# A change to a kernel

A Trainium2 kernel in raw Bass. Each change is traced through the code before it is run; then its result is given, and at the end why.

## The inputs

From the reference program:

~~~python
kernel_name = 'mk_seq_postln_d4_jaxref_r8_10c649'
~~~

The reference program's inputs, by name, type and shape:

~~~text
L0_attn_x: float32 [2, 512, 256]
L0_attn_wq: float32 [256, 256]
L0_attn_wk: float32 [256, 256]
L0_attn_wv: float32 [256, 256]
L0_attn_wu: float32 [256, 256]
L0_attn_wo: float32 [256, 256]
L0_ffn_Wg: float32 [8, 256, 256]
L0_ffn_Wu: float32 [8, 256, 256]
L0_ffn_Wd: float32 [8, 256, 256]
L0_ffn_Ga: float32 [2, 256, 64]
L0_ffn_Gb: float32 [2, 64, 256]
L0_ffn_Ua: float32 [2, 256, 64]
L0_ffn_Ub: float32 [2, 64, 256]
L0_ffn_Da: float32 [2, 256, 64]
L0_ffn_Db: float32 [2, 64, 256]
L0_ffn_Wr: float32 [256, 8]
L0_ffn_temperature: float32 [1]
L1_attn_w_q: float32 [256, 2048]
L1_attn_w_kv: float32 [256, 1024]
L1_attn_w_dense: float32 [2048, 256]
L1_ffn_wg: float32 [32, 256]
L1_ffn_w1: float32 [32, 256, 96]
L1_ffn_v1: float32 [32, 256, 96]
L1_ffn_w2: float32 [32, 96, 256]
L2_attn_W_kvD: float32 [64, 256]
L2_attn_W_qD: float32 [64, 256]
L2_attn_W_kU: float32 [128, 64]
L2_attn_W_vU: float32 [256, 64]
L2_attn_W_qU: float32 [128, 64]
L2_attn_W_rk: float32 [128, 256]
L2_attn_W_rq: float32 [128, 64]
L2_attn_W_o: float32 [256, 256]
L2_ffn_w_up_q: int32 [1024, 256]
L2_ffn_w_up_scale: float32 [1024, 4]
L2_ffn_b_up: float32 [1024]
L2_ffn_w_up_lora_a: float32 [256, 16]
L2_ffn_w_up_lora_b: float32 [16, 1024]
L2_ffn_w_down_q: int32 [256, 1024]
L2_ffn_w_down_scale: float32 [256, 16]
L2_ffn_b_down: float32 [256]
L2_ffn_w_down_lora_a: float32 [1024, 16]
L2_ffn_w_down_lora_b: float32 [16, 256]
L3_attn_Wq: float32 [256, 2048]
L3_attn_Wk: float32 [256, 2048]
L3_attn_Wv: float32 [256, 2048]
L3_attn_Wo: float32 [2048, 256]
L3_attn_lambda_q1: float32 [64]
L3_attn_lambda_k1: float32 [64]
L3_attn_lambda_q2: float32 [64]
L3_attn_lambda_k2: float32 [64]
L3_attn_gn_weight: float32 [2048]
L3_attn_gn_bias: float32 [2048]
L3_ffn_w1: float32 [704, 256]
L3_ffn_w2: float32 [704, 256]
L3_ffn_w3: float32 [256, 704]
~~~

## The kernel

This version passes the check below. Parts that the changes do not touch are left out, as marked.

~~~python
import math
from contextlib import ExitStack
import concourse.bass as bass
from concourse import mybir
P = 128
F32 = mybir.dt.float32
BF16 = mybir.dt.bfloat16
I32 = mybir.dt.int32
F32R = mybir.dt.float32r
ALU = mybir.AluOpType
ACT = mybir.ActivationFunctionType
AX = mybir.AxisListType
D = 256
NT = 8
T = NT * P
DC = D // P
BATCH = 2
SEQ = T // BATCH
HALF = 512
QT = SEQ // P
# ... lines 21 to 26 left out
    def __init__(self, sem, base=0):
        self.sem, self.base, self.n = sem, base, 0
# ... lines 29 to 51 left out
    def sb(self, name, shape, dt=F32):
        return self.stack.enter_context(self.nc.sbuf_tensor(f"{self.name}_{name}", shape, dt))
    def sem(self, name):
        return self.nc.alloc_semaphore(f"{self.name}_{name}")
# ... lines 56 to 61 left out
    for slot in range(2):
# ... lines 63 to 68 left out
        for slot in range(2):
            turn(n - 2 + slot, slot, False, True)
def finish_layer(nc, env, name, nk, hidden, w, out=None, exact_w=False, whole=True):
    bank, x_tok, x_feat = env.bank, env.x_tok, env.x_feat
    with Stage(nc, name) as st:
# ... lines 74 to 87 left out
        block = st.stack.enter_context(nc.Block())
        @block.tensor
        def _(pe):
# ... lines 91 to 98 left out
            def chunk(k, slot, first, last):
# ... lines 100 to 104 left out
                for t in range(NT):
# ... lines 106 to 108 left out
                    else:
                        mm = product(k, slot, t, start=first and slot == 0, stop=False)
                if not last:
                    mm.then_inc(used, 1)
            in_pairs(pe, nk, chunk)
            if out is None:
                for t in range(NT):
# ... lines 116 to 120 left out
                    for c in range(DC):
                        mm = nc.tensor.transpose(bank[2 * half + c][:, i * P:(i + 1) * P], x_tok[:, t, c * P:(c + 1) * P], env.ident[:])
                        if i == 3:
                            mm.then_inc(transposed, 1)
        @block.gpsimd
        def _(pool):
            def chunk(k, slot, first, last):
                pool.wait_ge(high_made, k * 2 + 2)
                if not first:
                    pool.wait_ge(used, k - 1)
                nc.gpsimd.tensor_tensor(w_lo[:, slot:slot + 1], w[:, ds(k), :], w_hi[:, slot:slot + 1].bitcast(F32),
                                        ALU.subtract).then_inc(w_split, 1)
            if not exact_w:
                in_pairs(pool, nk, chunk)
        @block.vector
        def _(dve):
            def chunk(k, slot, first, last):
# ... lines 138 to 160 left out
            if out is None:
                for j in range(4):
                    half, c = j // 2, j % 2
                    cols = slice(half * HALF, (half + 1) * HALF)
# ... lines 165 to 168 left out
        def _(act):
            def chunk(k, slot, first, last):
# ... lines 171 to 182 left out
            if out is None:
                for j in range(4):
                    half, c = j // 2, j % 2
                    cols = slice(half * HALF, (half + 1) * HALF)
                    act.wait_ge(transposed, j + 1)
                    if whole:
                        nc.scalar.activation(x_feat[:, c, cols], bank[j], ACT.Copy).then_inc(copied, 1)
                    nc.scalar.activation(env.x_hi[:, c, cols], bank[j], ACT.Copy).then_inc(copied, 1)
        @block.sync
        def _(sp):
            if out is not None:
                for t in range(NT):
                    if t < DVE_TILES:
                        sp.wait_ge(normed, t + 1)
                    else:
                        sp.wait_ge(normed_act, t - DVE_TILES + 1)
                    sp.dma_start(out[t * P:(t + 1) * P, :], x_tok[:, t, :]).then_inc(stored, 16)
                sp.wait_ge(stored, 16 * NT)
def linear_attention(nc, env):
    bank, x_tok, ident, src = env.bank, env.x_tok, env.ident, env.src
    HEADS, HD = 16, 16
    names = ["L0_attn_wq", "L0_attn_wk", "L0_attn_wv", "L0_attn_wu", "L0_attn_wo"]
    with Stage(nc, "linatt") as st:
# ... lines 206 to 219 left out
        with ExitStack() as inner:
# ... lines 221 to 248 left out
            def _(sp):
                sp.dma_start(x_tok[:], src["L0_attn_x"].rearrange("b (t p) d -> p (b t) d", p=P)).then_inc(x_loaded, 16)
                for i, n in enumerate(names):
                    sp.dma_start(w_nat[:, i], src[n].rearrange("(c p) d -> p c d", p=P)).then_inc(w_loaded[i // 2], 16)
            @block.gpsimd
            def _(pool):
                pool.dma_start(env.ident[:], src["const_ident"]).then_inc(const_loaded, 16)
                pool.dma_start(causal_f32[:], src["const_causal"]).then_inc(const_loaded, 16)
                pool.dma_start(env.head_mask[:], src["const_head_mask"]).then_inc(const_loaded, 16)
                nc.gpsimd.memset(env.eps[:], LN_EPS).then_inc(const_made, 1)
                pool.wait_ge(const_loaded, 48)
                nc.gpsimd.tensor_copy(env.identb[:], env.ident[:]).then_inc(const_made, 1)
                nc.gpsimd.tensor_copy(env.causal[:], causal_f32[:]).then_inc(const_made, 1)
            w_jobs = [(c, 2 * pair) for pair in range(2) for c in range(DC)]
            @block.tensor
            def _(pe):
# ... lines 265 to 274 left out
                for c, first in w_jobs:
                    pe.wait_ge(w_loaded[first // 2], 32)
# ... lines 277 to 340 left out
            def _(act):
# ... lines 342 to 356 left out
                for j in range(4):
                    m, half = j // 2, j % 2
                    act.wait_ge(q_made, j + 1)
                    nc.scalar.activation(q_feat[:, m, half * HALF:(half + 1) * HALF], bank[j % 2][:], ACT.Relu,
                                         scale=0.25).then_inc(q_read, 1)
# ... lines 362 to 368 left out
                nc.scalar.activation(norm[:], norm[:], ACT.Sqrt, scale=1.0 / HD).then_inc(rooted, 1)
# ... lines 370 to 375 left out
            def _(dve):
# ... lines 377 to 379 left out
                for job, (hi, lo, c, cols) in enumerate(parts):
                    dve.wait_ge(t_copied_act, job + 1)
                    nc.vector.tensor_tensor(lo[:, c, cols], bank[job % 4], hi[:, c, cols].bitcast(F32), ALU.subtract).then_inc(t_low_made, 1)
# ... lines 383 to 420 left out
class GatedExperts:
# ... lines 422 to 437 left out
    def chunk(self, q):
        return q // self.CH % 2, q % self.CH, q % 2
    def split_high(self, act, i, q):
        slot, m, cs = self.chunk(q)
# ... lines 442 to 447 left out
        slot, m, cs = self.chunk(q)
# ... lines 449 to 484 left out
    def tensor_program(self, pe, groups, selector, w_bcast, before_first):
        nc, env = self.nc, self.env
        def turn(i, first, last):
            for q in range(2 * self.CH):
                slot, m, cs = self.chunk(q)
                pe.wait_ge(self.w_split, i * (2 * self.CH) + (q + 1))
                def spread(half):
                    nc.tensor.matmul(env.psum[:, 3 * half + 2:3 * half + 3, :], selector(m),
                                     w_bcast[:, ds(i * 2 + slot), half * HALF:(half + 1) * HALF], start=True, stop=True).then_inc(self.wb_made, 1)
                for half in range(2):
                    cols = slice(half * HALF, (half + 1) * HALF)
# ... lines 496 to 499 left out
                    for k, made in ((0, self.gate_made), (1, self.up_made)):
                        for c in range(DC):
                            mm = product3(nc, env.bank[3 * half + k], (self.w_hi[:, cs, k, c], self.w_lo[:, cs, k, c]),
                                          (env.x_hi[:, c, cols], env.x_lo[:, c, cols]), start=c == 0, stop=c == DC - 1)
                        mm.then_inc(made, 1)
# ... lines 505 to 511 left out
def golden_experts(nc, env):
    bank, x_feat, ident, src = env.bank, env.x_feat, env.ident, env.src
# ... lines 514 to 517 left out
    with Stage(nc, "golden") as st:
# ... lines 519 to 521 left out
        before = st.sb("before", [P, E, E])
# ... lines 523 to 543 left out
        with ExitStack() as inner:
# ... lines 545 to 576 left out
            def _(pool):
                nc.gpsimd.memset(ones3[:], 1.0).then_inc(ones_made, 1)
# ... lines 579 to 618 left out
            def _(act):
                act.wait_ge(vec, 1)
                act.wait_ge(logits_made, 1)
                nc.scalar.activation(inh[:].rearrange("p t e -> p (t e)"), bank[6][:, 0:NT * E], ACT.Sigmoid,
                                     scale=inv_temp[:]).then_inc(inhibited, 1)
                act.wait_ge(vec, 3)
                nc.scalar.activation(near[:], dist[:], ACT.Exp, scale=-1 / 0.1).then_inc(measured, 1)
                nc.scalar.activation(fallback[:], dist[:], ACT.Exp, scale=-1 / 0.3).then_inc(measured, 1)
# ... lines 627 to 629 left out
                def read_rows():
                    for half in range(2):
                        act.wait_ge(rows_made, half + 1)
                        nc.scalar.activation(w_rows[:, half * HALF:(half + 1) * HALF],
                                             bank[6 + half][0:E * 3, :].bitcast(BF16)[:, 0:HALF], ACT.Copy).then_inc(rows_read, 1)
# ... lines 635 to 692 left out
        for kt, at in chunks:
# ... lines 694 to 697 left out
def grouped_attention(nc, env):
    bank, x_feat, src = env.bank, env.x_feat, env.src
    HEADS, GROUPS, HD = 16, 4, 128
# ... lines 701 to 703 left out
    SCALE = HD ** -0.5
    wq = src["L1_attn_w_q"].rearrange("(c p) e -> p c e", p=P)
    wkv = src["L1_attn_w_kv"].rearrange("(c p) e -> p c e", p=P)
    with Stage(nc, "gqa") as st:
# ... lines 708 to 715 left out
        k_feat = st.sb("k_feat", [P, T])
        v_tok = st.sb("v_tok", [P, NT, HD])
        probs = st.sb("probs", [P, 2, QT, SEQ])
        probs_t = st.sb("probs_t", [P, QT, SEQ])
# ... lines 720 to 723 left out
        with ExitStack() as inner:
# ... lines 725 to 729 left out
            t_made, t_read_act, t_read_dve = sem("t_made"), sem("t_read_act"), sem("t_read_dve")
            ctx_made, ctx_read = sem("ctx_made"), sem("ctx_read")
# ... lines 732 to 738 left out
            def _(sp):
                def load(g):
                    sp.dma_start(wq_g[:], wq[:, :, bass.ts(g, HPG * HD)]).then_inc(w_loaded, 16)
                    sp.dma_start(wk_g[:], wkv[:, :, bass.ts(g, HD)]).then_inc(w_loaded, 16)
                    sp.dma_start(wv_g[:], wkv[:, :, GROUPS * HD:][:, :, bass.ts(g, HD)]).then_inc(w_loaded, 16)
                load(0)
                sp.dma_start(w_dense[:], src["L1_attn_w_dense"].rearrange("(h p) n -> p h n", p=P)).then_inc(dense_loaded, 16)
                with sp.Fori(0, GROUPS - 1) as i:
                    sp.wait_ge(proj_made, i * JOBS + JOBS)
                    load(i + 1)
                sp.wait_ge(dense_loaded, 16)
            @block.gpsimd
            def _(pool):
                nc.gpsimd.memset(zeros[:], 0.0).then_inc(zeroed, 1)
                pool.wait_ge(zeroed, 1)
                def split(g):
                    pool.wait_ge(w_loaded, g * 48 + 48)
                    for i, (raw, hi) in enumerate(((wk_g, wk_hi), (wq_g, wq_hi))):
                        nc.gpsimd.tensor_tensor(hi[:], raw[:], zeros[:, :, 0:raw.shape[2]], ALU.add).then_inc(w_rounded, 1)
                    for i, (raw, hi, lo) in enumerate(((wk_g, wk_hi, wk_lo), (wq_g, wq_hi, wq_lo))):
                        pool.wait_ge(w_rounded, g * 2 + (i + 1))
                        nc.gpsimd.tensor_tensor(lo[:], raw[:], hi[:].bitcast(F32), ALU.subtract).then_inc(w_split, 1)
                split(0)
                with pool.Fori(1, GROUPS) as g:
                    pool.wait_ge(proj_made, g * JOBS)
                    split(g)
            @block.tensor
            def _(pe):
                def project(g, j):
                    kind, h, half = jobs[j]
                    cols = slice(half * HALF, (half + 1) * HALF)
# ... lines 770 to 793 left out
                def attend(g, u):
                    b = u % BATCH
                    pe.wait_ge(t_read_act, g * UNITS + (u + 1))
                    pe.wait_ge(t_read_dve, g * (2 * UNITS) + 2 * (u + 1))
# ... lines 798 to 802 left out
                    last.then_inc(ctx_made, 1)
# ... lines 804 to 822 left out
            def _(act):
                def read_projection(g, j):
                    kind, h, half = jobs[j]
                    cols = slice(half * HALF, (half + 1) * HALF)
# ... lines 827 to 840 left out
                def context(g, u):
                    h, b = u // BATCH, u % BATCH
                    act.wait_ge(ctx_made, g * UNITS + (u + 1))
                    nc.scalar.activation(ctx[:, bass.ds(g * HPG + h, 1), b * SEQ:(b + 1) * SEQ], bank[6][:].unsqueeze(1),
                                         ACT.Copy).then_inc(ctx_read, 1)
                with act.Fori(0, GROUPS) as g:
# ... lines 847 to 852 left out
                    for u in range(UNITS):
# ... lines 854 to 856 left out
                        nc.scalar.activation(probs_t[:, 0, :], bank[4][:], ACT.Copy).then_inc(t_read_act, 1)
# ... lines 858 to 861 left out
            def _(dve):
# ... lines 863 to 877 left out
                with dve.Fori(0, GROUPS) as g:
                    maxima(g, 0)
                    normalise(g, 0)
                    for u in range(UNITS):
# ... lines 882 to 884 left out
                        nc.vector.tensor_copy(probs_t[:, 1, 0:3 * P], bank[5][:, 0:3 * P]).then_inc(t_read_dve, 1)
                        dve.wait_ge(t_made, g * (3 * UNITS) + (3 * u + 3))
                        nc.vector.tensor_copy(probs_t[:, 2, 0:2 * P], bank[7][:, 0:2 * P])
                        nc.vector.tensor_copy(probs_t[:, 3, 0:P], bank[7][:, 2 * P:3 * P]).then_inc(t_read_dve, 1)
# ... lines 889 to 891 left out
def top8_experts(nc, env):
    bank, x_feat, ident, src = env.bank, env.x_feat, env.ident, env.src
# ... lines 894 to 899 left out
    with Stage(nc, "top8") as st:
        down_w = st.sb("down_w", [P, GROUPS * CH, D])
        hidden = st.sb("hidden", [P, GROUPS * CH, T])
        with Stage(nc, "top8_work") as work:
# ... lines 904 to 908 left out
            w_rows = work.sb("w_rows", [E * 3, T], BF16)
            w_bcast = work.sb("w_bcast", [ROWS, GROUPS, T], BF16)
# ... lines 911 to 965 left out
            def _(act):
                act.wait_ge(router_made, 1)
                nc.scalar.activation(router_t[:].rearrange("p c e -> p (c e)"), bank[7][:, 0:DC * E], ACT.Copy).then_inc(router_read, 1)
                for q in range(2):
                    ge.split_high(act, 0, q)
                act.wait_ge(vec, 2)
                nc.scalar.activation(score[:], score[:], ACT.Exp).then_inc(exped, 1)
                def read_rows():
                    for half in range(2):
                        act.wait_ge(rows_made, half + 1)
                        nc.scalar.activation(w_rows[:, half * HALF:(half + 1) * HALF],
                                             bank[6 + half][0:E * 3, :].bitcast(BF16)[:, 0:HALF], ACT.Copy).then_inc(rows_read, 1)
                ge.scalar_program(act, GROUPS, read_rows)
# ... lines 979 to 1008 left out
def latent_attention(nc, env):
    bank, x_feat, ident, src = env.bank, env.x_feat, env.ident, env.src
    HEADS, HD, L = 16, 16, 64
    PAD = 32
    HPC = P // PAD
    CHUNKS = HEADS // HPC
    PARTS = 4
    STACK = PARTS * HD
    PAIR = P // STACK
    PAIRS = HEADS // PAIR
    PUNITS = PAIR * BATCH
    UNITS = 2 * PUNITS
    SCALE = 1.0 / math.sqrt(HD)
    RAW = 768
    W = lambda n: src[f"L2_attn_W_{n}"]
    with Stage(nc, "mla") as st:
        wo_t = st.sb("wo_t", [P, CHUNKS, D])
        qk_parts = st.sb("qk_parts", [P, NT, 2, HEADS, PARTS, HD], F32R)
        v_pad = st.sb("v_pad", [P, NT, HEADS, PAD])
        ctx = st.sb("ctx", [P, CHUNKS, T])
        with Stage(nc, "mla_proj") as pr:
# ... lines 1030 to 1033 left out
            o_pad = pr.sb("o_pad", [P, DC, HEADS, PAD])
            down_t = pr.sb("down_t", [P, 2 * D])
            up_t = pr.sb("up_t", [P, 3 * P])
            latent = pr.sb("latent", [P, T])
# ... lines 1038 to 1049 left out
            def _(sp):
                for dst, dram in ((down_nat[0:L, :], W("kvD")), (down_nat[L:P, :], W("qD")),
                                  (up_nat[:, 0, 0:L], W("kU")), (up_nat[:, 0, L:P], W("qU")),
                                  (up_nat[:, 1:3, 0:L], W("vU").rearrange("(c p) l -> p c l", p=P)),
                                  (up_nat[:, 1, L:P], W("rq")), (up_nat[:, 2, L:P], W("rq")),
                                  (rk_nat[:], W("rk")), (o_nat[:], W("o").rearrange("(c p) d -> p c d", p=P))):
                    sp.dma_start(dst, dram).then_inc(w_loaded, 16)
                sp.dma_start(cos[:], src["const_cos"]).then_inc(table_loaded, 16)
                sp.dma_start(sin[:], src["const_sin"]).then_inc(table_loaded, 16)
            @block.tensor
            def _(pe):
# ... lines 1061 to 1069 left out
                for half in range(2):
                    for c in range(DC):
                        last = nc.tensor.matmul(bank[4 + half][:], down_t[:, c * P:(c + 1) * P],
                                                x_feat[:, c, half * HALF:(half + 1) * HALF], start=c == 0, stop=c == 1)
# ... lines 1074 to 1083 left out
                for t in range(NT):
# ... lines 1085 to 1087 left out
                    tok = slice(t * P, (t + 1) * P)
# ... lines 1089 to 1095 left out
            tiles = lambda half: slice(half * QT, (half + 1) * QT)
# ... lines 1097 to 1100 left out
            def _(act):
# ... lines 1102 to 1113 left out
                for half in range(2):
                    act.wait_ge(latent_made, half + 1)
                    nc.scalar.activation(latent[:, half * HALF:(half + 1) * HALF], bank[4 + half][:], ACT.Copy).then_inc(latent_read, 1)
# ... lines 1117 to 1132 left out
            def _(pool):
                nc.gpsimd.memset(o_pad[:], 0.0).then_inc(zeroed, 1)
                pool.wait_ge(zeroed, 1)
                pool.wait_ge(w_loaded, 9 * 16)
                nc.gpsimd.tensor_copy(o_pad[:].rearrange("p c h e -> p (c h) e")[:, :, 0:HD],
                                      o_nat[:].rearrange("p c (h e) -> p (c h) e", e=HD)).then_inc(o_padded, 1)
                nc.gpsimd.memset(v_pad[:], 0.0).then_inc(zeroed, 1)
                pool.wait_ge(zeroed, 2)
                for t in range(NT):
                    s = t % 2
                    pool.wait_ge(proj_read, 2 * t + 2)
                    nc.gpsimd.tensor_copy(v_pad[:, t, :, 0:HD], raw[:, s, P:3 * P].rearrange("p (h e) -> p h e", e=HD))
                    for z in range(2):
                        last = nc.gpsimd.tensor_copy(qk_tok[:, t, z, :, 0:HD // 2],
                                                     raw[:, s, z * 4 * P:z * 4 * P + P].rearrange("p (h e) -> p h e", e=HD // 2))
                    last.then_inc(placed, 1)
# ... lines 1149 to 1165 left out
                    nc.vector.tensor_tensor(part(half, 1), qk_tok[:, tiles(half)].rearrange("p t z h e -> p (t z h) e"),
                                            part(half, 0).bitcast(F32), ALU.subtract).then_inc(split_made, 1)
                    dve.wait_ge(split_made, half + 1)
                    nc.vector.tensor_copy(k_part(half, 3), k_part(half, 1).bitcast(F32))
                    nc.vector.tensor_copy(q_part(half, 2), q_part(half, 1).bitcast(F32))
# ... lines 1171 to 1183 stand in the diff
            t_made, t_read_act, t_read_dve = at.sem("t_made"), at.sem("t_read_act"), at.sem("t_read_dve")
            ctx_made, ctx_read = at.sem("ctx_made"), at.sem("ctx_read")
            block = at.stack.enter_context(nc.Block())
            FEAT_JOBS = {0: [(0, 7)], 1: [(1, 5), (2, 7)], 2: [(3, 7)], 3: []}
            place = lambda u: (u // PUNITS, u // PAIR % BATCH, u % PAIR)
            @block.sync
            def _(sp):
                def stage_v(m, slot):
                    sp.dma_start(v_pair[:, slot], v_pad[:].rearrange("p t h e -> p t (h e)")[:, :, bass.ts(m, PAIR * PAD)]).then_inc(v_staged[slot], 16)
                def stage_qk(m):
                    sp.dma_start(qk_pair[:].rearrange("p t z e -> p (t z) e"),
                                 qk_parts[:].bitcast(F32).rearrange("p t z h s e -> p (t z) (h s e)")[:, :, bass.ts(m, P)]).then_inc(qk_staged, 16)
                stage_qk(0)
                stage_v(0, 0)
                stage_v(1, 1)
                sp.wait_ge(feat_made, 4)
                stage_qk(1)
                with sp.Fori(0, PAIRS // 2 - 1) as i:
                    for slot in range(2):
                        sp.wait_ge(feat_made, i * 8 + (slot + 2) * 4)
# ... lines 1204 to 1209 stand in the diff
                    if k == 0:
                        pe.wait_ge(qk_staged, pair * 16 + 16)
                    z, half = k // 2, k % 2
                    for i in range(4):
                        last = nc.tensor.transpose(bank[b][:, i * P:(i + 1) * P], qk_pair[:, 4 * half + i, z, :], ident[:])
# ... lines 1215 to 1251 stand in the diff
                            for k, b in FEAT_JOBS[u % PUNITS]:
                                feature_job(pair + 1, (u // PUNITS + 1) % 2, k, b)
                                done = k + 1
                        pe.wait_ge(probs_ready, n + 1)
                        if done:
                            pe.wait_ge(feat_read, (pair + 1) * 4 + done)
# ... lines 1258 to 1260 left out
                pe.wait_ge(feat_read, 4)
# ... lines 1262 to 1264 left out
                    turn(i, False, False)
                turn(CHUNKS - 1, False, True)
                attend(CHUNKS * UNITS - 1, UNITS - 1, CHUNKS - 1)
            @block.scalar
# ... lines 1269 to 1277 stand in the diff
                        nc.scalar.activation(probs[:, u % 2, qt, 0:(qt + 1) * P], bank[qt][:, 0:(qt + 1) * P], ACT.Exp,
                                             bias=neg_max[:, u % 2, qt:qt + 1],
                                             accum_out=row_sum[:, u % 2, qt:qt + 1]).then_inc(exped, 1)
                def context(chunk, p, b):
                    rows = slice(p * PAIR * PAD, (p + 1) * PAIR * PAD)
                    act.wait_ge(ctx_made, chunk * (2 * BATCH) + (p * BATCH + b + 1))
                    nc.scalar.activation(ctx[rows, ds(chunk), b * SEQ:(b + 1) * SEQ], bank[6][rows].unsqueeze(1),
                                         ACT.Copy).then_inc(ctx_read, 1)
                def turn(i, first, last):
                    for u in range(UNITS):
                        n = i * UNITS + u
                        pair = i * 2 + u // PUNITS
                        if not (last and u >= PUNITS):
                            for k, b in FEAT_JOBS[u % PUNITS]:
                                read_features(pair + 1, (u // PUNITS + 1) % 2, k, b)
# ... lines 1293 to 1302 stand in the diff
                turn(0, True, False)
                with act.Fori(1, CHUNKS - 1) as i:
                    turn(i, False, False)
                turn(CHUNKS - 1, False, True)
                context(CHUNKS - 1, 1, BATCH - 1)
            @block.vector
            def _(dve):
# ... lines 1310 to 1321 left out
                        tile = probs[:, s, qt, 0:(qt + 1) * P]
                        last = nc.vector.tensor_scalar(tile, tile, inv_sum[:, s, qt:qt + 1], None, ALU.mult)
                    last.then_inc(probs_ready, 1)
                def turn(i, first, last):
                    for u in range(UNITS):
# ... lines 1327 to 1337 stand in the diff
                normalise(0, 0)
                turn(0, True, False)
                with dve.Fori(1, CHUNKS - 1) as i:
                    turn(i, False, False)
                turn(CHUNKS - 1, False, True)
        finish_layer(nc, env, "fin4", CHUNKS, ctx, wo_t, out=env.out if env.last == 5 else None, whole=False)
def four_bit_ffn(nc, env):
    bank, x_tok, ident, src = env.bank, env.x_tok, env.ident, env.src
    H, R, BLOCK = 1024, 16, 64
    HC = H // P
    W = lambda n: src[f"L2_ffn_{n}"]
    with Stage(nc, "q4") as st:
        up_hi, up_lo = (st.sb(f"up_{n}", [P, DC, H], F32R) for n in ("hi", "lo"))
        down_t = st.sb("down_t", [P, HC, D])
        hidden = st.sb("hidden", [P, HC, T])
# ... lines 1353 to 1367 left out
        with ExitStack() as inner:
# ... lines 1369 to 1376 left out
            def _(sp):
                sp.dma_start(up_q[:], W("w_up_q").rearrange("(c p) d -> p c d", p=P)).then_inc(up_loaded, 16)
                sp.dma_start(up_scale[:], W("w_up_scale").rearrange("(c p) k -> p c k", p=P)).then_inc(up_loaded, 16)
                for dst, dram in ((up_a[:], W("w_up_lora_a").rearrange("(c p) r -> p c r", p=P)), (up_b[:], W("w_up_lora_b")),
                                  (down_a[:], W("w_down_lora_a").rearrange("(c p) r -> p c r", p=P)), (down_b[:], W("w_down_lora_b")),
                                  (b_rows[:], W("b_up").rearrange("(c p) -> c p", p=P)), (b_down[:], W("b_down").partition_broadcast(P))):
                    sp.dma_start(dst, dram).then_inc(small_loaded, 16)
                sp.dma_start(down_q[:], W("w_down_q").rearrange("(c p) h -> p c h", p=P)).then_inc(down_loaded, 16)
                sp.dma_start(down_scale[:], W("w_down_scale").rearrange("(c p) k -> p c k", p=P)).then_inc(down_loaded, 16)
            @block.gpsimd
            def _(pool):
                pool.wait_ge(small_loaded, 6 * 16)
                nc.gpsimd.tensor_tensor(x_tok[:], x_tok[:], b_down[:].unsqueeze(1).to_broadcast([P, NT, D]), ALU.add).then_inc(biased, 1)
            @block.vector
            def _(dve):
                for i, (loaded, q, nat, scale, blocks) in enumerate(((up_loaded, up_q, up_nat, up_scale, HC * D // BLOCK),
                                                                     (down_loaded, down_q, down_nat, down_scale, DC * H // BLOCK))):
                    flat = lambda a: a[:].rearrange("p c d -> p (c d)")
                    dve.wait_ge(loaded, 32)
                    nc.vector.tensor_scalar(flat(nat), flat(q), 7.5, None, ALU.subtract).then_inc(centred, 1)
                    dve.wait_ge(centred, i + 1)
                    whole = flat(nat).rearrange("p (k e) -> p k e", e=BLOCK)
                    nc.vector.tensor_tensor(whole, whole, flat(scale).unsqueeze(2).to_broadcast([P, blocks, BLOCK]),
                                            ALU.mult).then_inc(dequantised, 1)
                for j in range(4):
                    dve.wait_ge(w_read, j + 1)
                    part = (slice(None), j // 2, slice((j % 2) * 512, (j % 2 + 1) * 512))
                    nc.vector.tensor_tensor(up_lo[part], bank[j][:], up_hi[part].bitcast(F32), ALU.subtract).then_inc(up_split, 1)
            @block.tensor
            def _(pe):
# ... lines 1407 to 1424 left out
                for j in range(4):
                    pe.wait_ge(up_split, j + 1)
                    for i in range(2):
                        hc, cols = 2 * j + i, bank[j][:, i * D:(i + 1) * D]
                        nc.tensor.matmul(cols, down_at[:, hc * P:(hc + 1) * P], down_b[:], start=True, stop=False)
                        for c in range(DC):
                            last = nc.tensor.matmul(cols[:, c * P:(c + 1) * P], down_nat[:, c, hc * P:(hc + 1) * P],
                                                    ident[:], start=False, stop=c == DC - 1)
                    last.then_inc(w_made, 1)
                for j in range(2 * HC):
# ... lines 1435 to 1437 left out
                    for c in range(DC):
                        unit, cols = slice(hc * P, (hc + 1) * P), slice(half * HALF, (half + 1) * HALF)
                        last = product3(nc, bank[4 + j % 4][:], (up_hi[:, c, unit], up_lo[:, c, unit]),
                                        (env.x_hi[:, c, cols], env.x_lo[:, c, cols]), start=c == 0, stop=c == 1)
                    last.then_inc(hidden_made, 1)
            @block.scalar
            def _(act):
# ... lines 1445 to 1456 left out
                for j in range(2 * HC):
                    hc, half = j // 2, j % 2
                    act.wait_ge(hidden_made, j + 1)
                    nc.scalar.activation(hidden[:, hc, half * HALF:(half + 1) * HALF], bank[4 + j % 4][:], ACT.Relu,
                                         bias=b_up[:, hc:hc + 1]).then_inc(hidden_read, 1)
        finish_layer(nc, env, "fin5", HC, hidden, down_t, out=env.out if env.last == 6 else None)
def differential_attention(nc, env):
    bank, psum, x_feat, ident, src = env.bank, env.psum, env.x_feat, env.ident, env.src
    HEADS, DH = 16, 64
    HD = 2 * DH
    LAMBDA_INIT = 0.8
    SCALE = 1.0 / math.sqrt(DH)
# ... lines 1469 to 1472 left out
    with Stage(nc, "diff") as st:
# ... lines 1474 to 1478 left out
        with Stage(nc, "diff_att") as at:
            lam_in = at.sb("lam_in", [P, 4, DH])
            lam_prod = at.sb("lam_prod", [P, 2, DH])
            lam_dot = at.sb("lam_dot", [P, 2])
            neg_lam = at.sb("neg_lam", [P, 1])
            w = at.sb("w", [P, 2, 3, DC, HD])
            w_hi, w_lo = (at.sb(f"w_{n}", [P, 2, 2, DC, HD], F32R) for n in ("hi", "lo"))
            zeros = at.sb("zeros", [P, 2, DC, HD])
            q_both = [at.sb(f"q{m}_both", [P, T], F32R) for m in (1, 2)]
            k_twice = [at.sb(f"k{m}_twice", [P, T], F32R) for m in (1, 2)]
            k_low = at.sb("k_low", [P, T], F32R)
            v_tok = at.sb("v_tok", [P, 2, NT, HD])
            probs = at.sb("probs", [P, QT, 2, SEQ])
            mixed = at.sb("mixed", [P, 2, QT, SEQ])
            mixed_t = at.sb("mixed_t", [P, 2, QT, SEQ])
            neg_max = at.sb("neg_max", [P, QT, 2])
            row_sum = at.sb("row_sum", [P, QT, 2])
            inv_sum = at.sb("inv_sum", [P, TURN, QT, 2])
            ratio = at.sb("ratio", [P, QT])
            sem = at.sem
# ... lines 1499 to 1507 left out
            ctx_made, ctx_read, stats_made = sem("ctx_made"), sem("ctx_read"), sem("stats_made")
            block = at.stack.enter_context(nc.Block())
            high = [slice(0, DH), slice(DH, P)]
            other = [slice(DH, P), slice(0, DH)]
            @block.sync
            def _(sp):
                def load(h, slot):
                    for j, n in enumerate("kqv"):
                        sp.dma_start(w[:, slot, j], dram[n][:, :, bass.ts(h, HD)]).then_inc(w_loaded[slot], 16)
                load(0, 0)
                load(1, 1)
                for i, n in enumerate(("q1", "k1", "q2", "k2")):
                    sp.dma_start(lam_in[:, i], src[f"L3_attn_lambda_{n}"].partition_broadcast(P)).then_inc(lam_loaded, 16)
                sp.dma_start(gn_rows[:, 0], src["L3_attn_gn_weight"].rearrange("(h p) -> h p", p=P)).then_inc(gn_loaded, 16)
                sp.dma_start(gn_rows[:, 1], src["L3_attn_gn_bias"].rearrange("(h p) -> h p", p=P)).then_inc(gn_loaded, 16)
                with sp.Fori(0, PAIRS - 1) as i:
                    for slot in range(2):
                        sp.wait_ge(proj_made, i * (4 * PROJ) + (slot + 1) * 2 * PROJ)
                        load(i * 2 + (slot + 2), slot)
                sp.wait_ge(gn_loaded, 32)
            @block.gpsimd
            def _(pool):
                def split(head, slot, loaded):
                    pool.wait_ge(w_loaded[slot], loaded)
                    nc.gpsimd.tensor_tensor(w_hi[:, slot], w[:, slot, 0:2], zeros[:], ALU.add).then_inc(w_rounded, 1)
                    pool.wait_ge(w_rounded, head + 1)
                    nc.gpsimd.tensor_tensor(w_lo[:, slot], w[:, slot, 0:2], w_hi[:, slot].bitcast(F32),
                                            ALU.subtract).then_inc(w_split, 1)
                nc.gpsimd.memset(zeros[:], 0.0).then_inc(zeroed, 1)
                pool.wait_ge(zeroed, 1)
                for slot in range(2):
                    split(slot, slot, 48)
                with pool.Fori(0, PAIRS - 1) as i:
                    for slot in range(2):
                        pool.wait_ge(proj_made, i * (4 * PROJ) + (slot + 1) * 2 * PROJ)
                        split(i * 2 + (slot + 2), slot, i * 48 + 96)
            @block.tensor
            def _(pe):
                def project(unit, u, j):
                    slot, half = (u // 2) % 2, u % 2
                    cols = slice(half * HALF, (half + 1) * HALF)
                    if j == 0 and (not isinstance(unit, int) or unit):
                        pe.wait_ge(q_low_made, unit)
                    elif j == 1:
                        pe.wait_ge(k_low_made, unit + 1)
                    elif j == 2:
                        pe.wait_ge(v_read, unit + 1)
                    if j != 1:
                        for c in range(DC):
                            last = product3(nc, bank[7], (w_hi[:, slot, j // 2, c], w_lo[:, slot, j // 2, c]),
                                            (env.x_hi[:, c, cols], env.x_lo[:, c, cols]), start=c == 0, stop=c == DC - 1)
# ... lines 1559 to 1565 left out
                def score_pair(unit, b, qt):
# ... lines 1567 to 1571 left out
                    if qt >= 2 or not isinstance(unit, int) or unit:
                        pe.wait_ge(exped, n - 1)
                    queries = slice(b * SEQ + qt * P, b * SEQ + (qt + 1) * P)
                    keys = slice(b * SEQ, (b + 1) * SEQ)
# ... lines 1576 to 1580 left out
                def transpose_chunk(unit, u, kt):
                    if kt >= 2 or not isinstance(unit, int) or unit:
                        pe.wait_ge(t_read, unit * QT + (kt - 1))
                    for qt in range(QT):
                        last = nc.tensor.transpose(bank[4 + kt % 2][:, qt * P:(qt + 1) * P],
                                                   mixed[:, u % 2, qt, kt * P:(kt + 1) * P], ident[:])
                    last.then_inc(t_made, 1)
                def context(unit, u, qts):
                    slot, b = u // 2, u % 2
                    if qts[0] == 0:
                        pe.wait_ge(v_read, unit + 1)
                        pe.wait_ge(t_read, unit * QT + QT)
                        if not isinstance(unit, int) or unit:
                            pe.wait_ge(ctx_read, unit)
                    for qt in qts:
                        for kt in range(QT):
                            last = nc.tensor.matmul(bank[6][:, qt * P:(qt + 1) * P], mixed_t[:, u % 2, kt, qt * P:(qt + 1) * P],
                                                    v_tok[:, slot, b * QT + kt, :], start=kt == 0, stop=kt == QT - 1)
                    if qts[-1] == QT - 1:
                        last.then_inc(ctx_made, 1)
                def turn(i, first, last):
# ... lines 1602 to 1651 left out
            def _(act):
                def k_high(unit, u):
                    cols = slice(u % 2 * HALF, (u % 2 + 1) * HALF)
# ... lines 1655 to 1658 left out
                def k_copy(unit, u):
                    cols = slice(u % 2 * HALF, (u % 2 + 1) * HALF)
# ... lines 1661 to 1664 left out
                def q_high(unit, u):
                    cols = slice(u % 2 * HALF, (u % 2 + 1) * HALF)
# ... lines 1667 to 1684 left out
                def copy_transposed(unit, u, kt):
                    act.wait_ge(t_made, unit * QT + (kt + 1))
                    nc.scalar.activation(mixed_t[:, u % 2, kt, :], bank[4 + kt % 2], ACT.Copy).then_inc(t_read, 1)
# ... lines 1688 to 1727 left out
            def _(dve):
                def k_lower(unit, u):
                    cols = slice(u % 2 * HALF, (u % 2 + 1) * HALF)
# ... lines 1731 to 1735 left out
                def q_lower(unit, u):
                    cols = slice(u % 2 * HALF, (u % 2 + 1) * HALF)
# ... lines 1738 to 1757 left out
                def read_context(unit, u, head):
                    b = u % 2
                    dve.wait_ge(ctx_made, unit + 1)
# ... lines 1761 to 1813 left out
        with Stage(nc, "diff_norm") as no:
# ... lines 1815 to 1822 left out
            feat_made, feat_read, wo_loaded = no.sem("feat_made"), no.sem("feat_read"), no.sem("wo_loaded")
            block = no.block()
            @block.sync
            def _(sp):
                sp.dma_start(wo[:], src["L3_attn_Wo"].rearrange("(h p) n -> p h n", p=P)).then_inc(wo_loaded, 16)
                sp.wait_ge(wo_loaded, 16)
# ... lines 1829 to 1849 left out
            def _(pe):
                for i in range(2):
                    last = nc.tensor.transpose(bank[7][:, i * HEADS:(i + 1) * HEADS], gn_rows[:, i, :], ident[0:HEADS, 0:HEADS])
                last.then_inc(gn_made, 1)
                for h in range(HEADS):
                    pe.wait_ge(normed, h + 1)
                    for half in range(2):
                        n = 2 * h + half
                        if half:
                            pe.wait_ge(normed_act, h + 1)
                        if n >= 4:
                            pe.wait_ge(feat_read, n - 3)
                        for k in range(4):
                            last = nc.tensor.transpose(bank[n % 4][:, k * P:(k + 1) * P], ctx_tok[:, 4 * half + k, h, :], ident[:])
                        last.then_inc(feat_made, 1)
            @block.scalar
            def _(act):
# ... lines 1867 to 1869 left out
                nc.scalar.activation(gn[:].rearrange("p i h -> p (i h)"), bank[7][:, 0:2 * HEADS], ACT.Copy,
                                     scale=1.0 - LAMBDA_INIT).then_inc(gn_read, 1)
                act.wait_ge(gn_read, 1)
                act.wait_ge(vec, 9)
                def normalise(h):
                    for t in ACT_TILES:
                        n = h * NT + t
                        last = nc.scalar.activation(ctx_tok[:, t, h, :], ctx_tok[:, t, h, :], ACT.Identity,
                                                    scale=var[:, n:n + 1], bias=spread[:, n:n + 1])
# ... lines 1879 to 1881 left out
                for n in range(2 * HEADS):
# ... lines 1883 to 1886 left out
                    nc.scalar.activation(feat[:, h, half * HALF:(half + 1) * HALF], bank[n % 4], ACT.Identity,
                                         scale=gn[:, 0, h:h + 1], bias=gn[:, 1, h:h + 1]).then_inc(feat_read, 1)
            no.close_block()
            finish_layer(nc, env, "fin6", HEADS, feat, wo, out=env.out if env.last == 7 else None, whole=False)
def ternary_ffn(nc, env):
    bank, ident, src = env.bank, env.ident, env.src
    H, EPS = 704, 1e-8
    HC = -(-H // P)
    LAST = H - (HC - 1) * P
    rows = lambda c: P if c < HC - 1 else LAST
    with Stage(nc, "tern") as st:
# ... lines 1898 to 1906 left out
        with ExitStack() as inner:
# ... lines 1908 to 1916 left out
            def _(sp):
                for i in range(2):
                    w = src[f"L3_ffn_w{i + 1}"]
                    sp.dma_start(w_nat[i][:, 0:HC - 1, :], w[0:(HC - 1) * P, :].rearrange("(c p) d -> p c d", p=P)).then_inc(w_loaded[i], 16)
                    sp.dma_start(w_nat[i][0:LAST, HC - 1, :], w[(HC - 1) * P:H, :]).then_inc(w_loaded[i], 16)
                sp.dma_start(w_nat[2][:], src["L3_ffn_w3"].rearrange("(c p) h -> p c h", p=P)).then_inc(w_loaded[2], 16)
            @block.gpsimd
            def _(pool):
                nc.gpsimd.memset(ones[:], 1.0).then_inc(filled, 1)
# ... lines 1926 to 1999 left out
            def _(act):
# ... lines 2001 to 2019 left out
                for j in range(2 * HC):
# ... lines 2021 to 2028 left out
                    nc.scalar.activation(gate[0:r, s, :], bank[4 + 2 * s][0:r, :], ACT.Sigmoid, scale=-1.0).then_inc(gated, 1)
        finish_layer(nc, env, "fin7", HC, hidden, w3_t, out=env.out if env.last == 8 else None, exact_w=True)
def program(nc, src, out, last=8):
    env = Env()
    env.golden = (1.0 / math.e, 0.5 - math.log(4.0 / 3.0), 0.5)
    env.src, env.out, env.last = src, out.rearrange("b s d -> (b s) d"), last
    with ExitStack() as keep:
        sb = lambda n, shape, dt=F32: keep.enter_context(nc.sbuf_tensor(n, shape, dt))
# ... lines 2037 to 2046 left out
        env.bank = [env.psum[:, i, :] for i in range(8)]
# ... lines 2048 to 2052 left out
LAST = 8
# ... lines 2054 to 2084 left out
~~~

## The check

Each version is built for the chip and then run in the instruction-level simulator with its race detector on. The run must end, and the outputs must be finite and agree with the reference within bounds. A version can fail by a data race, a semaphore race, a deadlock, NaN or inf, wrong values, a read of memory that it has not written, or a refusal by the build. The simulator fills memory that was never written with NaN and refuses most reads of bytes that still belong to an earlier tile.

## Change 1, to the kernel above

~~~diff
--- before.py
+++ after.py
@@ -1171,13 +1171,15 @@
         with Stage(nc, "mla_att") as at:
             qk_pair = at.sb("qk_pair", [P, NT, 2, P])
             v_pair = at.sb("v_pair", [P, 2, NT, PAIR * PAD])
-            qk_feat = at.sb("qk_feat", [P, 2, 2, T], F32R)
+            k_feat = at.sb("k_feat", [P, 2, T], F32R)
+            q_own = at.sb("q_own", [P, 2, PAIR, T], F32R)
             probs = at.sb("probs", [P, 2, QT, SEQ])
-            probs_t = at.sb("probs_t", [P, QT, SEQ])
+            probs_t = at.sb("probs_t", [P, PAIR, QT, SEQ])
             neg_max = at.sb("neg_max", [P, 2, QT])
             row_sum = at.sb("row_sum", [P, 2, QT])
             inv_sum = at.sb("inv_sum", [P, 2, QT])
             qk_staged, feat_made, feat_read = (at.sem(n) for n in ("qk_staged", "feat_made", "feat_read"))
+            q_zeroed = at.sem("q_zeroed")
             v_staged = [at.sem("v_staged0"), at.sem("v_staged1")]
             scores_made, maxed, exped = at.sem("scores_made"), at.sem("maxed"), at.sem("exped")
             inverted, probs_ready = at.sem("inverted"), at.sem("probs_ready")
@@ -1204,6 +1206,9 @@
                         stage_qk(i * 2 + (slot + 2))
                         sp.wait_ge(ctx_made, i * (2 * BATCH) + (slot + 1) * BATCH)
                         stage_v(i * 2 + (slot + 2), slot)
+            @block.gpsimd
+            def _(pool):
+                nc.gpsimd.memset(q_own[:], 0.0).then_inc(q_zeroed, 1)
             @block.tensor
             def _(pe):
                 def feature_job(pair, slot, k, b):
@@ -1215,37 +1220,36 @@
                     last.then_inc(feat_made, 1)
                 def scores(n, u, pair):
                     p, b, j = place(u)
-                    rows = slice(STACK * j, STACK * (j + 1))
                     if u % PUNITS == 0:
                         pe.wait_ge(feat_read, pair * 4 + 4)
                     for qt in range(QT):
                         if not isinstance(n, int) or n:
                             pe.wait_ge(exped, (n - 1) * QT + (qt + 1))
-                        nc.tensor.matmul(bank[qt][:, 0:(qt + 1) * P], qk_feat[rows, p, 1, b * SEQ + qt * P:b * SEQ + (qt + 1) * P],
-                                         qk_feat[rows, p, 0, b * SEQ:b * SEQ + (qt + 1) * P], start=True, stop=False)
+                        nc.tensor.matmul(bank[qt][:, 0:(qt + 1) * P], q_own[:, p, j, b * SEQ + qt * P:b * SEQ + (qt + 1) * P],
+                                         k_feat[:, p, b * SEQ:b * SEQ + (qt + 1) * P], start=True, stop=False)
                         nc.tensor.matmul(bank[qt][:, qt * P:(qt + 1) * P], env.identb[:], env.causal[:],
                                          start=False, stop=True).then_inc(scores_made, 1)
                 def attend(n, u, chunk):
-                    p, b, j = place(u)
+                    p, b, last_head = place(u)
                     pe.wait_ge(t_read_act, n + 1)
                     pe.wait_ge(t_read_dve, n * 2 + 2)
-                    if u % PUNITS == 0:
+                    if b == 0:
                         pe.wait_ge(v_staged[p], chunk * 16 + 16)
-                    if j == 0 and (not isinstance(chunk, int) or chunk or p or b):
+                    if not isinstance(chunk, int) or chunk or p or b:
                         pe.wait_ge(ctx_read, chunk * (2 * BATCH) + (p * BATCH + b))
-                    rows = slice(PAD * (PAIR * p + j), PAD * (PAIR * p + j + 1))
                     for kt in range(QT):
-                        last = nc.tensor.matmul(bank[6][rows, kt * P:SEQ], v_pair[:, p, b * QT + kt, PAD * j:PAD * (j + 1)],
-                                                probs_t[:, kt, 0:SEQ - kt * P], start=kt == 0, stop=kt == QT - 1)
-                    if j == PAIR - 1:
-                        last.then_inc(ctx_made, 1)
+                        for j in range(PAIR):
+                            rows = slice(PAD * (PAIR * p + j), PAD * (PAIR * p + j + 1))
+                            mm = nc.tensor.matmul(bank[6][rows, kt * P:SEQ], v_pair[:, p, b * QT + kt, PAD * j:PAD * (j + 1)],
+                                                  probs_t[:, j, kt, 0:SEQ - kt * P], start=kt == 0, stop=kt == QT - 1)
+                    mm.then_inc(ctx_made, 1)
                 def turn(i, first, last):
                     for u in range(UNITS):
                         n = i * UNITS + u
                         pair = i * 2 + u // PUNITS
                         if not (last and u == UNITS - 1):
                             scores(n + 1, (u + 1) % UNITS, i * 2 + (u + 1) // PUNITS)
-                        if not (first and u == 0):
+                        if u % PAIR == 0 and not (first and u == 0):
                             attend(n - 1, (u - 1) % UNITS, i if u else i - 1)
                         done = 0
                         if not (last and u >= PUNITS):
@@ -1269,9 +1273,15 @@
             def _(act):
                 def read_features(pair, slot, k, b):
                     z, half = k // 2, k % 2
+                    cols = slice(half * HALF, (half + 1) * HALF)
                     act.wait_ge(feat_made, pair * 4 + (k + 1))
-                    nc.scalar.activation(qk_feat[:, slot, z, half * HALF:(half + 1) * HALF], bank[b],
-                                         ACT.Copy, scale=SCALE if z else 1.0).then_inc(feat_read, 1)
+                    if z:
+                        for j in range(PAIR):
+                            rows = slice(STACK * j, STACK * (j + 1))
+                            last = nc.scalar.activation(q_own[rows, slot, j, cols], bank[b][rows], ACT.Copy, scale=SCALE)
+                        last.then_inc(feat_read, 1)
+                    else:
+                        nc.scalar.activation(k_feat[:, slot, cols], bank[b], ACT.Copy).then_inc(feat_read, 1)
                 def exps(n, u):
                     for qt in range(QT):
                         act.wait_ge(maxed, n * QT + (qt + 1))
@@ -1293,10 +1303,11 @@
                         if not (last and u == UNITS - 1):
                             exps(n + 1, u + 1)
                         act.wait_ge(t_made, n * 3 + 1)
-                        nc.scalar.activation(probs_t[:, 0, :], bank[4][:], ACT.Copy).then_inc(t_read_act, 1)
+                        nc.scalar.activation(probs_t[:, u % PAIR, 0, :], bank[4][:], ACT.Copy).then_inc(t_read_act, 1)
                         if u % PAIR == 0 and not (first and u == 0):
                             p, b, j = place((u - 1) % UNITS)
                             context(i if u else i - 1, p, b)
+                act.wait_ge(q_zeroed, 1)
                 for k in range(4):
                     read_features(0, 0, k, k)
                 exps(0, 0)
@@ -1327,11 +1338,12 @@
                         n = i * UNITS + u
                         if not (last and u == UNITS - 1):
                             maxima(n + 1, u + 1)
+                        j = u % PAIR
                         dve.wait_ge(t_made, n * 3 + 2)
-                        nc.vector.tensor_copy(probs_t[:, 1, 0:3 * P], bank[5][:, 0:3 * P]).then_inc(t_read_dve, 1)
+                        nc.vector.tensor_copy(probs_t[:, j, 1, 0:3 * P], bank[5][:, 0:3 * P]).then_inc(t_read_dve, 1)
                         dve.wait_ge(t_made, n * 3 + 3)
-                        nc.vector.tensor_copy(probs_t[:, 2, 0:2 * P], bank[7][:, 0:2 * P])
-                        nc.vector.tensor_copy(probs_t[:, 3, 0:P], bank[7][:, 2 * P:3 * P]).then_inc(t_read_dve, 1)
+                        nc.vector.tensor_copy(probs_t[:, j, 2, 0:2 * P], bank[7][:, 0:2 * P])
+                        nc.vector.tensor_copy(probs_t[:, j, 3, 0:P], bank[7][:, 2 * P:3 * P]).then_inc(t_read_dve, 1)
                         if not (last and u == UNITS - 1):
                             normalise(n + 1, u + 1)
                 maxima(0, 0)
~~~

### Trace

1. Hunks, in order.
- Allocation: `qk_feat` becomes `k_feat [P,2,T]` and `q_own [P,2,PAIR,T]`, both F32R. `probs_t` gains a head axis, and semaphore `q_zeroed` is new.
- Pool: one memset of `q_own`.
- PE `scores`: full 128-row operands replace 64-row slices.
- PE `attend`: one call now serves both heads (bank 6, `v_pair`, `probs_t[:, j]`).
- PE `turn`: `attend` runs only when `u % PAIR == 0`.
- ACT: `read_features` splits q by head, the bank 4 copy goes to `probs_t[:, u % PAIR, 0]`, and there is a wait on `q_zeroed`.
- DVE: copies from banks 5 and 7 go to `probs_t[:, j, ...]`.

2. Constants: STACK = 64, PAIR = 2, PUNITS = 4, UNITS = 8, CHUNKS = 4, QT = 4. `place(u)` gives (u//4, u//2 % 2, u % 2).

3. Space. The outer stage holds 4096 + 65536 + 16384 + 16384 = 102400 bytes per partition. The attention stage holds 8192 + 4096 + 8192 + 16384 + 16384 + 16384 + 96 = 69728. If `x_tok`, `x_feat`, `x_hi` and `x_lo` take 8192 each, the sum is 204896, against about 212992 usable by the Trainium skill's SBUF page. The remaining persistent tiles are left out, so no exact total exists. The visible ones are small identities and masks, and about 8 KB is left.

4. Is `q_own` defined everywhere before `scores` reads it? Pool zeroes it all. ACT runs `act.wait_ge(q_zeroed, 1)` before its first `read_features`, and head j then overwrites rows 64j to 64j+63. PE waits `feat_read` at `pair * 4 + 4`, which follows those writes. The other head's rows stay zero in both slots, so the 128-row product equals the old 64-row one. The activations start at partition 0 or 64 on both sides. The Trainium skill does not say whether a memset may have an F32R output, so a small doubt about the build remains.

5. Does the merged `attend` accumulate properly? For p = 0 the outputs are bank 6 rows 0–31 and 32–63, which are separate quadrants. Each has `start` at kt = 0 covering all 512 columns, so one head's start does not clear the other's bits. The last `mm` carries `ctx_made`, and matmuls complete in program order. Counts are one per (p, b), four per chunk, as before. `v_staged` is awaited at b == 0, which is the first call for each p. The `ctx_read` wait comes before each call except the very first.

6. Can `probs_t` be overwritten too early? Slot 0 for unit 2 is written after `t_made` reaches 7. Those transposes follow `attend(1, ...)` on PE in turn 2. Slot 1 for unit 3 is later still. The last pair, units 30 and 31, is served by the final call with n = 31, which waits `t_read_act` 32 and `t_read_dve` 64. The new axis closes this.

7. Which waits disappeared with the skipped calls? The old `attend(n - 1, ...)` ran every turn but the first and contained `pe.wait_ge(t_read_act, n + 1)` and `pe.wait_ge(t_read_dve, n * 2 + 2)`. With argument n-1 these meant that banks 4, 5 and 7 of unit n-1 had been copied out. They also protected the next PE writes into those banks. On odd u neither wait now runs.

8. Turn 0 on PE: `scores(1, ...)`, `feature_job(1, 1, 0, 7)`, wait `probs_ready` 1 and `feat_read` 5, then the transposes of unit 0. These raise `t_made` to 3 and leave data in banks 4, 5 and 7. DVE in turn 0 does `maxima(1, 1)`, waits `t_made` 2, copies `bank[5][:, 0:3 * P]`, waits `t_made` 3, copies twice from bank 7, then runs `normalise(1, 1)`.

9. Turn 1 on PE: `scores(2, ...)` waits `exped` 5 to 8, and `attend` is skipped because 1 % 2 is not 0. FEAT_JOBS[1] is `[(1, 5), (2, 7)]`, so `feature_job` transposes into bank 5 and then bank 7. Its body is fully printed: its only wait is `qk_staged`, and only for k == 0. For k = 1 and 2 it has none.

10. Does `exped` 8 imply that DVE finished its bank 5 copy of unit 0? `exps(1, 1)` on ACT waits `maxed` up to 8, which `maxima(1, 1)` supplies. That call stands before the copies in DVE's program. ACT's exps come before its own `t_made` wait too. So no edge runs from the copies to `exped` 8.

11. Does `pe.wait_ge(probs_ready, n + 1)` help? In turn 1 it asks for 2, supplied by `normalise(1, 1)`, which follows the DVE copies in that strict FIFO. It does order unit 1's transposes into banks 5 and 7. But it is placed after the `feature_job` loop, so it does not protect those two jobs. PE may write bank 5 while DVE reads it, and likewise bank 7. By the skill's PSUM page, a TensorE write and a VectorE read on one bank and quadrant together collide, and the read can return wrong data. The same holds at u = 5 in chunks 0 to 2.

12. Bank 4 on odd turns: at u = 1 the wait `feat_read` (pair + 1) * 4 + 3 follows ACT's copy of unit 0, since ACT does that copy in turn 0 and reads features in turn 1. At u = 3, FEAT_JOBS[3] is empty, so `done` is 0. Then `probs_ready` 4 does not imply ACT's copy of unit 2, because `exps(3, 3)` precedes that copy. The transpose call itself is left out, so this second exposure is not needed for the verdict.

13. Even turns: u = 2 calls `attend(1, ...)`, waiting `t_read_act` 2 and `t_read_dve` 4, so its job into bank 7 is ordered. No wait cycle appears: apart from `v_staged`, each `attend` waits only for copies of earlier turns, and ACT's `context` at even u waits for a `ctx_made` that PE issues before that turn's transposes.

14. Forecast: the operand rewrite and the zeroing trace clean. The skipped calls remove the `t_read_dve` edge ahead of the feature jobs in turn 1, leaving PE writes to banks 5 and 7 unordered against DVE reads. A data race is expected first. Wrong values would only be its consequence, and a build refusal over the F32R memset is the lesser alternative.

Verdict before the run: it fails with a data race (chance of passing: 5 in 100).

### Result

The version was refused by the build.

~~~text
AssertionError: memset: ap has dtype dt.float32r, which MEMSET cannot write (the compiler back end fails NEFF generation with NCC_IXCG864, an ISA check); memset a float32 bitcast of the access pattern instead, ap.bitcast(dt.float32), which fills it with the constant's float32 bits (a float32r matmul truncates the low 12 mantissa bits of whatever the tile holds)
  line 2094, in kernel: program(nc, src, out, LAST)
  line 2062, in program: layer(nc, env)
  line 1209, in latent_attention: @block.gpsimd
  line 1211, in _: nc.gpsimd.memset(q_own[:], 0.0).then_inc(q_zeroed, 1)
~~~

## Trying a fix

The message says that MEMSET cannot write dtype float32r. The operand is `q_own[:]`, which the change allocates as F32R and clears in its new Pool block. Step 4 only doubted this memset. The repair has to write float32 zeros over the same bytes, so the view is bitcast while the tile stays F32R for the matmuls. The other printed memsets write tiles not declared F32R.

The refusal hides the lost ordering of steps 9 and 12. On odd turns PE skips `attend`, so it no longer waits until `t_read_act` reaches n and `t_read_dve` reaches 2n. Those waits return in `turn`, on odd u only, before the feature jobs and the transposes. `attend` keeps its own for even turns and the final call.

~~~diff
--- before.py
+++ after.py
@@ -1209,5 +1209,5 @@
             @block.gpsimd
             def _(pool):
-                nc.gpsimd.memset(q_own[:], 0.0).then_inc(q_zeroed, 1)
+                nc.gpsimd.memset(q_own[:].bitcast(F32), 0.0).then_inc(q_zeroed, 1)
             @block.tensor
             def _(pe):
@@ -1252,4 +1252,7 @@
                         if u % PAIR == 0 and not (first and u == 0):
                             attend(n - 1, (u - 1) % UNITS, i if u else i - 1)
+                        if u % PAIR:
+                            pe.wait_ge(t_read_act, n)
+                            pe.wait_ge(t_read_dve, n * 2)
                         done = 0
                         if not (last and u >= PUNITS):
~~~

The float32 view removes the refused dtype, and zero has the same bits in both. At turn 1 PE now waits for counts 1 and 2, supplied by the copies of unit 0 before banks 5 and 7 are rewritten. The kernel before the change had the same waits at this place, so no wait cycle is expected. The remaining risk lies in left-out lines and in the two interleaved accumulation groups of bank 6, in separate quadrants. Chance of passing: 84 in 100.

The patched version passed the check.

The run confirms that the bitcast memset builds and that the whole version passes in the simulator, not run on a chip. It cures the refusal without changing the zeroing. No run tested the added waits alone, so the race is not proven. At u = 3 and 7 the `t_read_dve` wait adds no needed order, since `probs_ready` n + 1 follows those copies. "The other printed memsets" guesses at left-out declarations, such as `ones3`.

## Why change 1 failed

The deciding rule comes from the build's message: a memset's output pattern must not carry float32r. Zero is all zero bits, so the truncation in a float32r matmul loses nothing. Before the change no printed memset filled `qk_feat`, the F32R tile it replaces: ACT wrote it.

The code shows a second fault, which no run showed by itself. By the Trainium skill's PSUM page, a TensorE write and a ScalarE or VectorE read must not meet in one bank and quadrant, and the chip does not arbitrate between them, so a semaphore has to order them. Before the change the call of `attend` in every turn but the first gave that order.

On a chip. The build refuses this version, so no program exists and nothing reaches a chip.

The trace in hindsight. Step 4 raised the right question, whether a memset may have an F32R output, but left it as "a small doubt". The last step then said that the zeroing traces clean, expected a data race first and ranked a refusal as "the lesser alternative". A build refusal is met before any race, so this operand needed settling first. The printed code gave a hint though not the rule: the other memsets shown whose dtype is visible fill non-F32R tiles, and F32R weight tiles are filled by `tensor_tensor`.

Steps 7 to 11 name a second fault: on turns u = 1 and 5 nothing orders the `feature_job` writes to banks 5 and 7 after DVE's copies. That reading agrees with the code, but the refusal kept the failing version from reaching the race detector. The patched version has the order again on every odd turn, and its `t_read_act` wait also closes the bank 4 doubt of step 12.

To carry over. When a change adds a memset, look up the dtype of the access pattern it writes: a float32r pattern is refused, and the message's cure is to memset a float32 bitcast of it, for instance with `.bitcast(F32)`; this is to be settled before any ordering question because the build checks it first.
